# A change to a kernel

A Trainium2 kernel in Tile. Each change is traced through the code before it is run; then its result is given, and at the end why.

## The inputs

From the reference program:

~~~python
kernel_name = 'mk_flamingo_gated_d1_seqx_r2_0bf9e9'
~~~

The reference program's inputs, by name, type and shape:

~~~text
x: float32 [16, 256, 1024]
ctx_512: float32 [16, 256, 256]
g_xattn: float32 [1]
g_ffn: float32 [1]
L0_ffn_w_cls: float32 [64, 1024]
L0_ffn_bias: float32 [64]
L0_ffn_w_gate_up: float32 [32, 1024, 1024]
L0_ffn_w_down: float32 [32, 512, 1024]
~~~

## The kernel

This version passes the check below.

~~~python
import math
from contextlib import ExitStack
import concourse.bacc as bacc
import concourse.bass as bass
import concourse.tile as tile
from concourse import bass_utils, mybir
from concourse._compat import with_exitstack
F16 = mybir.dt.float16
F32 = mybir.dt.float32
I32 = mybir.dt.int32
AF = mybir.ActivationFunctionType
ALU = mybir.AluOpType
AX = mybir.AxisListType
PSUM = bass.MemoryType.PSUM
DRAM = bass.MemoryType.DRAM
P = 128
B, S, H = 16, 256, 1024
CT = 256
QH, KV, D, G = 32, 8, 32, 4
T = B * S
NT = T // P
E, Z, TOPK = 32, 32, 8
NE = E + Z
I = 512
CAP = 512
NB = CAP // P
HC = H // P
IC = I // P
ROW = H + E
WS = 64.0
EPS = 1e-5
@with_exitstack
def block_kernel(ctx, tc, x, ctxv, g_xattn, g_ffn, w_cls, bias, w_gu, w_dn, out, nb=B, moe=True, ne=E):
    nc = tc.nc
    xf = x.rearrange("b s h -> (b s) h")
    cp = ctx.enter_context(tc.tile_pool(name="cp", bufs=1))
    dp = ctx.enter_context(tc.tile_pool(name="dp", bufs=1, space=DRAM))
    xg = dp.tile([T + P, ROW], F32, name="xg")
    cum = dp.tile([E * NT, P], F32, name="cum")
    ones_f = cp.tile([P, P], F32, name="ones_f")
    nc.gpsimd.memset(ones_f, 1.0)
    ones_h = cp.tile([P, P], F16, name="ones_h")
    nc.gpsimd.memset(ones_h, 1.0)
    tri = cp.tile([P, P], F16, name="tri")
    nc.gpsimd.affine_select(tri, ones_h, pattern=[[1, P]], compare_op=ALU.is_ge,
                            fill=0.0, base=0, channel_multiplier=-1)
    ident = cp.tile([P, P], F16, name="ident")
    nc.gpsimd.affine_select(ident, tri, pattern=[[-1, P]], compare_op=ALU.is_ge,
                            fill=0.0, base=0, channel_multiplier=1)
    bias_b = cp.tile([P, NE], F32, name="bias_b")
    nc.sync.dma_start(bias_b, bias.rearrange("(o n) -> o n", o=1).to_broadcast([P, NE]))
    tg = cp.tile([P, 2], F32, name="tg")
    nc.sync.dma_start(tg[:, 0:1], g_xattn.rearrange("(o n) -> o n", o=1).to_broadcast([P, 1]))
    nc.sync.dma_start(tg[:, 1:2], g_ffn.rearrange("(o n) -> o n", o=1).to_broadcast([P, 1]))
    nc.scalar.activation(tg, tg, AF.Tanh)
    gscale = cp.tile([P, 1], F32, name="gscale")
    nc.vector.tensor_scalar_mul(gscale, tg[:, 1:2], 1.5)
    incl = cp.tile([P, E, NT + 1], F32, name="incl")
    nc.vector.memset(incl, 0.0)
    bcol = cp.tile([E, NT + 1], F32, name="bcol")
    nc.vector.memset(bcol, 0.0)
    sloti = cp.tile([P, NB], I32, name="sloti")
    nc.gpsimd.iota(sloti, pattern=[[P, NB]], base=0, channel_multiplier=1)
    slot = cp.tile([P, NB], F32, name="slot")
    nc.vector.tensor_copy(slot, sloti)
    erowi = cp.tile([P, E], I32, name="erowi")
    nc.gpsimd.iota(erowi, pattern=[[NT, E]], base=0, channel_multiplier=0)
    erow = cp.tile([P, E], F32, name="erow")
    nc.vector.tensor_copy(erow, erowi)
    wch = cp.tile([P, HC, NE], F16, name="wch")
    wcl = cp.tile([P, HC, NE], F16, name="wcl")
    with tc.tile_pool(name="wp", bufs=1) as wp:
        wc = wp.tile([NE, H], F32, name="wc")
        nc.sync.dma_start(wc, w_cls)
        h16 = wp.tile([NE, H], F16, name="h16")
        nc.scalar.mul(h16, wc, WS)
        l16 = wp.tile([NE, H], F16, name="l16")
        nc.vector.scalar_tensor_tensor(l16, wc, WS, h16, op0=ALU.mult, op1=ALU.subtract)
        nc.sync.dma_start_transpose(wch, h16)
        nc.sync.dma_start_transpose(wcl, l16)
        zt = wp.tile([P, ROW], F32, name="zt")
        nc.vector.memset(zt, 0.0)
        nc.sync.dma_start(xg[T:, :], zt)
        zf = wp.tile([P, H], F32, name="zf")
        nc.gpsimd.memset(zf, 0.0)
        nc.sync.dma_start(out[T:, :], zf)
    actx = ExitStack()
    p2 = actx.enter_context(tc.tile_pool(name="p2", bufs=2))
    p3 = actx.enter_context(tc.tile_pool(name="p3", bufs=3))
    p4 = actx.enter_context(tc.tile_pool(name="p4", bufs=4))
    ps_s = actx.enter_context(tc.tile_pool(name="ps_s", bufs=2, space=PSUM))
    ps_t = actx.enter_context(tc.tile_pool(name="ps_t", bufs=2, space=PSUM))
    ps_o = actx.enter_context(tc.tile_pool(name="ps_o", bufs=1, space=PSUM))
    ps_m = actx.enter_context(tc.tile_pool(name="ps_m", bufs=1, space=PSUM))
    atp = actx.enter_context(tc.tile_pool(name="atp", bufs=1))
    qsrcs, ksrcs, vs = [], [], []
    for i in range(3):
        vv = atp.tile([P, 2, KV, 2, D + 1], F16, name=f"vv{i}")
        nc.gpsimd.memset(vv[:, :, :, 0, D : D + 1], 1.0)
        nc.gpsimd.memset(vv[:, :, :, 1, D : D + 1], 0.0)
        vs.append(vv)
        if i == 2:
            continue
        ks = atp.tile([P, 2, KV, P], F16, name=f"ksrc{i}")
        nc.gpsimd.memset(ks[:, :, :, 96:128], 0.0)
        nc.gpsimd.memset(ks[:, :, :, 96:97], 1.0)
        ksrcs.append(ks)
        qs = atp.tile([P, QH, P], F16, name=f"qsrc{i}")
        nc.gpsimd.memset(qs[:, :, 96:128], 0.0)
        qsrcs.append(qs)
    def split_lo(eng, lo, full, hi):
        eng.tensor_sub(lo, full, hi)
    def rstd_of(mv, n, tagp):
        v = p3.tile([P, n], F32, tag=tagp + "v", name="v")
        nc.vector.tensor_scalar_add(v, mv[:, :, 1], EPS)
        y = p3.tile([P, n], F32, tag=tagp + "y", name="y")
        nc.vector.tensor_scalar(y.bitcast(I32), v.bitcast(I32), -0.5, float(0x5F3759DF),
                                op0=ALU.mult, op1=ALU.add)
        t = p3.tile([P, n], F32, tag=tagp + "t", name="t")
        for _ in range(4):
            nc.vector.scalar_tensor_tensor(t, y, -0.5, y, op0=ALU.mult, op1=ALU.mult)
            nc.vector.tensor_mul(t, t, v)
            nc.vector.scalar_tensor_tensor(y, t, 1.5, y, op0=ALU.add, op1=ALU.mult)
        nm = p3.tile([P, n], F32, tag=tagp + "m", name="nm")
        nc.vector.scalar_tensor_tensor(nm, mv[:, :, 0], -1.0, y, op0=ALU.mult, op1=ALU.mult)
        return y, nm
    def ln_stats(xt, tagp):
        st = p3.tile([P, 2, 2, 6], F32, tag=tagp + "st", name="st")
        mv = p3.tile([P, 2, 2], F32, tag=tagp + "mv", name="mv")
        for j in range(2):
            for c in range(2):
                nc.vector.bn_stats(st[:, j, c, :], xt[:, j, c * 512 : c * 512 + 512])
            nc.vector.bn_aggr(mv[:, j, :], st[:, j])
        return rstd_of(mv, 2, tagp)
    ISQ = 1.0 / math.sqrt(D)
    state = {}
    def stage_load(b):
        xt = p4.tile([P, 2, H], F32, tag="xt", name="xt")
        nc.sync.dma_start(xt, x[b].rearrange("(j p) h -> p j h", p=P))
        ct = p2.tile([P, 2, KV, D], F32, tag="ct", name="ct")
        nc.sync.dma_start(ct.rearrange("p j k d -> p j (k d)"), ctxv[b].rearrange("(j p) c -> p j c", p=P))
        ks = ksrcs[b % 2]
        vv = vs[b % 3]
        kT = p3.tile([P, KV, S], F16, tag="kT", name="kT")
        qT = p3.tile([P, QH, S], F16, tag="qT", name="qT")
        state[b] = dict(xt=xt, vv=vv, kT=kT, qT=qT)
        yield
        nc.scalar.copy(vv[:, :, :, 0, :D], ct)
        nc.vector.tensor_sub(vv[:, :, :, 1, :D], ct, vv[:, :, :, 0, :D])
        nc.vector.tensor_copy(ks[:, :, :, 0:32], vv[:, :, :, 0, :D])
        nc.vector.tensor_copy(ks[:, :, :, 32:64], vv[:, :, :, 0, :D])
        nc.vector.tensor_copy(ks[:, :, :, 64:96], vv[:, :, :, 1, :D])
        for j in range(2):
            nc.sync.dma_start_transpose(kT[:, :, j * P : j * P + P], ks[:, j].rearrange("p k c -> p (k c)"))
        yield
        r, nm = ln_stats(xt, "a")
        yield
        for j in range(2):
            xn = p2.tile([P, QH, D], F32, tag="xn", name="xn")
            nc.scalar.activation(xn.rearrange("p h d -> p (h d)"), xt[:, j], AF.Identity,
                                 bias=nm[:, j : j + 1], scale=r[:, j : j + 1])
            qs = qsrcs[j]
            nc.scalar.copy(qs[:, :, 0:32], xn)
            nc.vector.tensor_copy(qs[:, :, 64:96], qs[:, :, 0:32])
            split_lo(nc.gpsimd, qs[:, :, 32:64], xn, qs[:, :, 0:32])
            for c in range(4):
                nc.sync.dma_start_transpose(qT[:, c * 8 : c * 8 + 8, j * P : j * P + P],
                                            qs[:, c * 8 : c * 8 + 8, :].rearrange("p h c -> p (h c)"))
            yield
    def stage_max(b):
        s = state[b]
        qT, kT = s["qT"], s["kT"]
        for q in range(2):
            rm = p2.tile([P, 2, 16], F32, tag="rm", name="rm")
            for h2 in range(8):
                for j in range(2):
                    sc = ps_s.tile([P, 2, S], F32, tag="sc", name="sc")
                    for u in range(2):
                        h = 16 * q + 2 * h2 + u
                        nc.tensor.matmul(sc[:, u, :], qT[:96, h, j * P : j * P + P], kT[:96, h // G, :],
                                         start=True, stop=True)
                    nc.vector.reduce_max(rm[:, j, 2 * h2 : 2 * h2 + 2], sc, axis=AX.X)
                if h2 % 2 and h2 < 7:
                    yield
            rmh = p2.tile([P, 2, 16], F16, tag="rmh", name="rmh")
            nc.vector.tensor_scalar_mul(rmh, rm, -1.0)
            rmT = ps_m.tile([16, 2, P], F16, tag="m", name="rmT")
            for j in range(2):
                nc.tensor.transpose(rmT[:, j, :], rmh[:, j, :], ident)
            rmS = p2.tile([16, 2, P], F16, tag="rmS", name="rmS")
            nc.vector.tensor_copy(rmS, rmT)
            nc.sync.dma_start(qT[96:97, 16 * q : 16 * q + 16, :], rmS.rearrange("h j s -> h (j s)"))
            yield
    def stage_soft(b):
        s = state[b]
        qT, kT, vv, xt = s["qT"], s["kT"], s["vv"], s["xt"]
        def probs(c):
            ph = p3.tile([P, 2, G, S], F16, tag="ph", name="ph")
            pl = p3.tile([P, 2, G, S], F16, tag="pl", name="pl")
            for k in range(2):
                st = ps_t.tile([P, G, S], F32, tag="st", name="st")
                for u in range(2):
                    nc.tensor.matmul(st[:, 2 * u : 2 * u + 2, :], kT[:97, c, k * P : k * P + P],
                                     qT[:97, c * G + 2 * u : c * G + 2 * u + 2, :], start=True, stop=True)
                pf = p3.tile([P, G, S], F32, tag="pf", name="pf")
                nc.scalar.activation(pf, st, AF.Exp, scale=ISQ)
                nc.scalar.activation(ph[:, k], st, AF.Exp, scale=ISQ)
                split_lo(nc.gpsimd, pl[:, k], pf, ph[:, k])
            return ph, pl
        def values(c, ph, pl):
            o = ps_o.tile([P, 2, G, D + 1], F32, tag="o", name="o")
            for j in range(2):
                for g in range(G):
                    n = 0
                    for a, w in ((ph, 0), (ph, 1), (pl, 0)):
                        for k in range(2):
                            nc.tensor.matmul(o[:, j, g, :], a[:, k, g, j * P : j * P + P], vv[:, k, c, w, :],
                                             start=n == 0, stop=n == 5)
                            n += 1
            rc = p3.tile([P, 2, G], F32, tag="rc", name="rc")
            nc.vector.reciprocal(rc, o[:, :, :, D])
            nc.vector.tensor_scalar_mul(rc, rc, tg[:, 0:1])
            t1 = p3.tile([P, 2, G, D], F32, tag="t1", name="t1")
            nc.vector.tensor_mul(t1, o[:, :, :, :D], rc.unsqueeze(3).to_broadcast([P, 2, G, D]))
            cs = slice(c * P, c * P + P)
            nc.gpsimd.tensor_add(xt[:, :, cs], xt[:, :, cs], t1.rearrange("p j g d -> p j (g d)"))
        prev = None
        for c in range(KV):
            cur = probs(c)
            if prev:
                values(c - 1, *prev)
            prev = cur
            yield
        values(KV - 1, *prev)
        nc.sync.dma_start(out[b * S : b * S + S, :].rearrange("(j p) h -> p j h", p=P), xt)
    def stage_route(b):
        x1 = state[b]["xt"]
        r2, nm2 = ln_stats(x1, "b")
        yield
        for j in range(2):
            t = 2 * b + j
            xn = p2.tile([P, H], F32, tag="xn", name="xn2")
            nc.scalar.activation(xn, x1[:, j], AF.Identity, bias=nm2[:, j : j + 1], scale=r2[:, j : j + 1])
            rw = p2.tile([P, ROW], F32, tag="row", name="row")
            row = rw.bitcast(F16)
            nc.scalar.copy(row[:, :H], xn)
            split_lo(nc.vector, row[:, H : 2 * H], xn, row[:, :H])
            hT = p2.tile([P, 2 * HC, P], F16, tag="hT", name="hT")
            for u in range(2):
                nc.sync.dma_start_transpose(hT[:, u * HC : u * HC + HC, :], row[:, u * H : u * H + H])
            yield
            lg = ps_m.tile([P, NE], F32, tag="m", name="lg")
            n = 0
            for c in range(HC):
                for a, w in ((hT[:, c], wch), (hT[:, c], wcl), (hT[:, HC + c], wch)):
                    nc.tensor.matmul(lg, a, w[:, c, :], start=n == 0, stop=n == 3 * HC - 1)
                    n += 1
            mx = p3.tile([P, 1], F32, tag="mx", name="mx")
            nc.vector.reduce_max(mx, lg, axis=AX.X)
            nc.vector.tensor_scalar_mul(mx, mx, -1.0 / WS)
            sc = p3.tile([P, NE], F32, tag="scr", name="scr")
            se = p3.tile([P, 1], F32, tag="se", name="se")
            nc.scalar.activation(sc, lg, AF.Exp, bias=mx, scale=1.0 / WS, accum_out=se)
            nc.vector.reciprocal(se, se)
            nc.vector.tensor_scalar_mul(sc, sc, se)
            zz = p3.tile([P, NE], F32, tag="zz", name="zz")
            nc.vector.tensor_add(zz, sc, bias_b)
            m8 = p3.tile([P, 8], F32, tag="m8", name="m8")
            nc.vector.max(m8, zz)
            zr = p3.tile([P, NE], F32, tag="zr", name="zr")
            nc.vector.match_replace(zr, m8, zz, -3e38)
            mk = p3.tile([P, NE], F16, tag="mk", name="mk")
            nc.vector.tensor_tensor(mk, zr, zz, op=ALU.not_equal)
            nc.vector.tensor_mul(sc, sc, mk)
            sm = p3.tile([P, 2], F32, tag="sm", name="sm")
            nc.vector.reduce_sum(sm[:, 0:2], sc.rearrange("p (a e) -> p a e", a=2), axis=AX.X)
            f = p3.tile([P, 2], F32, tag="f", name="f")
            nc.vector.tensor_add(f[:, 0:1], sm[:, 0:1], sm[:, 1:2])
            nc.vector.tensor_scalar_add(f[:, 0:1], f[:, 0:1], 1e-20)
            nc.vector.reciprocal(f[:, 0:1], f[:, 0:1])
            nc.vector.scalar_tensor_tensor(f[:, 1:2], sm[:, 1:2], 1.5, f[:, 0:1], op0=ALU.mult, op1=ALU.mult)
            nc.vector.tensor_scalar_add(f[:, 1:2], f[:, 1:2], 1.0)
            nc.vector.scalar_tensor_tensor(f[:, 0:1], f[:, 0:1], gscale, f[:, 1:2], op0=ALU.mult, op1=ALU.mult)
            nc.vector.tensor_scalar(rw[:, H:], sc[:, :E], f[:, 0:1], 1.0 / WS,
                                    op0=ALU.mult, op1=ALU.mult)
            nc.sync.dma_start(xg[t * P : t * P + P, :], rw)
            cT = ps_m.tile([E, P], F32, tag="m", name="cT")
            nc.tensor.matmul(cT, mk[:, :E], tri, start=True, stop=True)
            cS = p3.tile([E, P], F32, tag="cS", name="cS")
            nc.vector.tensor_scalar_add(cS, cT, bcol[:, t : t + 1])
            nc.vector.tensor_copy(bcol[:, t + 1 : t + 2], cS[:, P - 1 : P])
            nc.sync.dma_start(cum.rearrange("(e j) p -> e j p", j=NT)[:, t, :], cS)
            tt = ps_m.tile([P, E], F32, tag="m", name="tt")
            nc.tensor.matmul(tt, ones_h, mk[:, :E], start=True, stop=True)
            nc.vector.tensor_add(incl[:, :, t + 1], incl[:, :, t], tt)
            yield
    for b in range(-2, nb + 1):
        work = []
        if 0 <= b < nb:
            work.append(stage_soft(b))
        if 0 <= b + 1 < nb:
            work.append(stage_max(b + 1))
        if 0 <= b + 2 < nb:
            work.append(stage_load(b + 2))
        if 0 <= b - 1 < nb:
            work.append(stage_route(b - 1))
        while work:
            work = [w for w in work if next(w, 1) is None]
    actx.close()
    if not moe:
        return
    wp = ctx.enter_context(tc.tile_pool(name="wpool", bufs=2))
    sp = ctx.enter_context(tc.tile_pool(name="stage", bufs=2))
    xp = ctx.enter_context(tc.tile_pool(name="xpool", bufs=2))
    rp = ctx.enter_context(tc.tile_pool(name="rpool", bufs=3))
    ap = ctx.enter_context(tc.tile_pool(name="apool", bufs=1))
    tp = ctx.enter_context(tc.tile_pool(name="tpool", bufs=2))
    ps_g = ctx.enter_context(tc.tile_pool(name="ps_g", bufs=2, space=PSUM))
    ps_y = ctx.enter_context(tc.tile_pool(name="ps_y", bufs=2, space=PSUM))
    jt = cp.tile([P, NB, E], F32, name="jt")
    for bk in range(NB):
        cmp = tp.tile([P, E, NT], F16, tag="cmp", name="cmp", bufs=1)
        nc.vector.tensor_scalar(cmp, incl[:, :, 1:], slot[:, bk : bk + 1], None, op0=ALU.is_le)
        nc.vector.reduce_sum(jt[:, bk], cmp, axis=AX.X)
    nc.vector.tensor_scalar_min(jt, jt, float(NT - 1))
    ridx = cp.tile([P, NB, E], I32, name="ridx")
    nc.vector.tensor_add(ridx, jt, erow.unsqueeze(1).to_broadcast([P, NB, E]))
    ex = {}
    def find(e):
        cg = tp.tile([P, NB, P], F32, tag="cg", name="cg", bufs=1)
        for bk in range(NB):
            nc.gpsimd.indirect_dma_start(
                out=cg[:, bk], out_offset=None, in_=cum,
                in_offset=bass.IndirectOffsetOnAxis(ap=ridx[:, bk, e : e + 1], axis=0),
                bounds_check=E * NT - 1, oob_is_err=False)
        nc.vector.tensor_tensor(cg, cg, slot.unsqueeze(2).to_broadcast([P, NB, P]), op=ALU.is_le)
        tk = tp.tile([P, NB], F32, tag="tk", name="tk")
        nc.vector.reduce_sum(tk, cg, axis=AX.X)
        nc.vector.scalar_tensor_tensor(tk, jt[:, :, e], float(P), tk, op0=ALU.mult, op1=ALU.add)
        pd = tp.tile([P, NB], F32, tag="pd", name="pd")
        nc.vector.tensor_scalar(pd, tk, float(T), slot[:, 0:1], op0=ALU.is_ge, op1=ALU.mult)
        ti = tp.tile([P, NB], I32, tag="ti", name="ti", bufs=3)
        nc.vector.tensor_add(ti, tk, pd)
        ex[e] = dict(ti=ti)
    def fetch(e, n):
        s = ex[e]
        xT = xp.tile([P, 2 * HC, CAP], F16, tag="xT", name="xT")
        sw = tp.tile([P, NB], F32, tag="sw", name="sw", bufs=3)
        s.update(xT=xT, sw=sw)
        for bk in range(n):
            g = rp.tile([P, ROW], F32, tag="g", name="g")
            nc.gpsimd.indirect_dma_start(
                out=g, out_offset=None, in_=xg,
                in_offset=bass.IndirectOffsetOnAxis(ap=s["ti"][:, bk : bk + 1], axis=0),
                bounds_check=T + P - 1, oob_is_err=False)
            nc.vector.tensor_copy(sw[:, bk : bk + 1], g[:, H + e : H + e + 1])
            gh = g.bitcast(F16)
            for u in range(2):
                nc.sync.dma_start_transpose(xT[:, u * HC : u * HC + HC, bk * P : bk * P + P],
                                            gh[:, u * H : u * H + H])
    def load(e):
        st = []
        for q in range(2):
            t = sp.tile([P, HC, 2, 256], F32, tag="st", name="stg")
            for a in range(2):
                nc.sync.dma_start(t[:, :, a, :], w_gu[e].rearrange("(c p) f -> p c f", p=P)[
                    :, :, a * I + q * 256 : a * I + q * 256 + 256])
            st.append(t.rearrange("p c a f -> p (c a f)"))
        t = sp.tile([P, IC, H], F32, tag="st", name="std")
        nc.sync.dma_start(t, w_dn[e].rearrange("(c p) h -> p c h", p=P))
        st.append(t.rearrange("p c h -> p (c h)"))
        ex[e]["st"] = st
    def convert(e):
        s = ex[e]
        hi, lo = [], []
        s["hi"], s["lo"] = hi, lo
        for q in range(3):
            tag = "wd" if q == 2 else f"wg{q}"
            h = wp.tile([P, 4096], F16, tag=tag + "h", name="wh")
            l = wp.tile([P, 4096], F16, tag=tag + "l", name="wl")
            hi.append(h)
            lo.append(l)
            for k in range(4):
                cs = slice(k * 1024, k * 1024 + 1024)
                src = s["st"][q][:, cs]
                nc.scalar.mul(h[:, cs], src, WS)
                nc.vector.scalar_tensor_tensor(l[:, cs], src, WS, h[:, cs], op0=ALU.mult, op1=ALU.subtract)
                yield
    def expert(e, n, side):
        s = ex[e]
        N = n * P
        xT = s["xT"]
        wh = [w.rearrange("p (c a f) -> p c a f", c=HC, a=2) for w in s["hi"][:2]]
        wl = [w.rearrange("p (c a f) -> p c a f", c=HC, a=2) for w in s["lo"][:2]]
        dh = s["hi"][2].rearrange("p (c h) -> p c h", c=IC)
        dl = s["lo"][2].rearrange("p (c h) -> p c h", c=IC)
        ah = ap.tile([P, IC, CAP], F16, tag="ah", name="ah")
        al = ap.tile([P, IC, CAP], F16, tag="al", name="al")
        for j in range(IC):
            gu = []
            for a in range(2):
                g = ps_g.tile([P, CAP], F32, tag=f"g{a}", name="g")
                fs = slice((j % 2) * P, (j % 2) * P + P)
                m = 0
                for c in range(HC):
                    for w, u in ((wh, 0), (wh, 1), (wl, 0)):
                        nc.tensor.matmul(g[:, :N], w[j // 2][:, c, a, fs], xT[:, u * HC + c, :N],
                                         start=m == 0, stop=m == 3 * HC - 1)
                        m += 1
                gu.append(g)
            sl = tp.tile([P, CAP], F32, tag="sl", name="sl")
            nc.scalar.activation(sl[:, :N], gu[0][:, :N], AF.Silu, scale=1.0 / WS)
            nc.vector.scalar_tensor_tensor(sl[:, :N], gu[1][:, :N], 1.0 / WS, sl[:, :N], op0=ALU.mult, op1=ALU.mult)
            nc.vector.tensor_copy(ah[:, j, :N], sl[:, :N])
            split_lo(nc.vector, al[:, j, :N], sl[:, :N], ah[:, j, :N])
            next(side, None)
            next(side, None)
            next(side, None)
        for bk in range(n):
            bs = slice(bk * P, bk * P + P)
            y = ps_y.tile([P, 2, 512], F32, tag="y", name="y")
            m = 0
            for c in range(IC):
                for a, w in ((ah, dh), (ah, dl), (al, dh)):
                    for hf in range(2):
                        nc.tensor.matmul(y[:, hf], a[:, c, bs], w[:, c, hf * 512 : hf * 512 + 512],
                                         start=m == 0, stop=m == 3 * IC - 1)
                    m += 1
            ys = tp.tile([P, H], F32, tag="ys", name="ys")
            nc.scalar.activation(ys[:, :512], y[:, 0], AF.Copy, scale=s["sw"][:, bk : bk + 1])
            nc.vector.tensor_scalar_mul(ys[:, 512:], y[:, 1], s["sw"][:, bk : bk + 1])
            nc.gpsimd.indirect_dma_start(
                out=out, out_offset=bass.IndirectOffsetOnAxis(ap=s["ti"][:, bk : bk + 1], axis=0),
                in_=ys, in_offset=None, compute_op=ALU.add)
        for _ in side:
            pass
    find(0)
    load(0)
    fetch(0, NB)
    for _ in convert(0):
        pass
    for e in range(ne):
        nxt = iter(())
        if e + 1 < ne:
            find(e + 1)
            load(e + 1)
            fetch(e + 1, NB)
            nxt = convert(e + 1)
        expert(e, NB, nxt)
        del ex[e]
def kernel(x, ctx_512, g_xattn, g_ffn, L0_ffn_w_cls, L0_ffn_bias, L0_ffn_w_gate_up, L0_ffn_w_down, nb=B, moe=True, ne=E):
    arrays = {
        "x": x, "ctx_512": ctx_512, "g_xattn": g_xattn, "g_ffn": g_ffn, "w_cls": L0_ffn_w_cls,
        "bias": L0_ffn_bias, "w_gate_up": L0_ffn_w_gate_up, "w_down": L0_ffn_w_down,
    }
    nc = bacc.Bacc("TRN2", target_bir_lowering=False, num_devices=1)
    ap = {k: nc.dram_tensor(k, v.shape, F32, kind="ExternalInput").ap() for k, v in arrays.items()}
    out = nc.dram_tensor("out", (T + P, H), F32, kind="ExternalOutput").ap()
    with tile.TileContext(nc) as tc:
        block_kernel(tc, ap["x"], ap["ctx_512"], ap["g_xattn"], ap["g_ffn"], ap["w_cls"], ap["bias"],
                     ap["w_gate_up"], ap["w_down"], out, nb=nb, moe=moe, ne=ne)
    res = bass_utils.run_bass_kernel_spmd(nc, [arrays], core_ids=[0])
    return res.results[0]["out"][:T].reshape(B, S, H)
~~~

## The check

Each version is built for the chip and then run in the instruction-level simulator with its race detector on. The run must end, and the outputs must be finite and agree with the reference within bounds. A version can fail by a data race, a semaphore race, a deadlock, NaN or inf, wrong values, a read of memory that it has not written, or a refusal by the build. The simulator fills memory that was never written with NaN and refuses most reads of bytes that still belong to an earlier tile. Tile gives a tile its slot at its first write; tiles of one tag take their slots in the order in which the code first writes them, while other ready work may be reordered; a deadlock over slots is found when the kernel is built.

## Change 1, to the kernel above

~~~diff
--- before.py
+++ after.py
@@ -35,19 +35,19 @@
     xf = x.rearrange("b s h -> (b s) h")
     cp = ctx.enter_context(tc.tile_pool(name="cp", bufs=1))
     dp = ctx.enter_context(tc.tile_pool(name="dp", bufs=1, space=DRAM))
+    actx = ExitStack()
+    atp = actx.enter_context(tc.tile_pool(name="atp", bufs=1))
     xg = dp.tile([T + P, ROW], F32, name="xg")
     cum = dp.tile([E * NT, P], F32, name="cum")
-    ones_f = cp.tile([P, P], F32, name="ones_f")
-    nc.gpsimd.memset(ones_f, 1.0)
-    ones_h = cp.tile([P, P], F16, name="ones_h")
+    ones_h = atp.tile([P, P], F16, name="ones_h")
     nc.gpsimd.memset(ones_h, 1.0)
-    tri = cp.tile([P, P], F16, name="tri")
+    tri = atp.tile([P, P], F16, name="tri")
     nc.gpsimd.affine_select(tri, ones_h, pattern=[[1, P]], compare_op=ALU.is_ge,
                             fill=0.0, base=0, channel_multiplier=-1)
-    ident = cp.tile([P, P], F16, name="ident")
+    ident = atp.tile([P, P], F16, name="ident")
     nc.gpsimd.affine_select(ident, tri, pattern=[[-1, P]], compare_op=ALU.is_ge,
                             fill=0.0, base=0, channel_multiplier=1)
-    bias_b = cp.tile([P, NE], F32, name="bias_b")
+    bias_b = atp.tile([P, NE], F32, name="bias_b")
     nc.sync.dma_start(bias_b, bias.rearrange("(o n) -> o n", o=1).to_broadcast([P, NE]))
     tg = cp.tile([P, 2], F32, name="tg")
     nc.sync.dma_start(tg[:, 0:1], g_xattn.rearrange("(o n) -> o n", o=1).to_broadcast([P, 1]))
@@ -57,7 +57,7 @@
     nc.vector.tensor_scalar_mul(gscale, tg[:, 1:2], 1.5)
     incl = cp.tile([P, E, NT + 1], F32, name="incl")
     nc.vector.memset(incl, 0.0)
-    bcol = cp.tile([E, NT + 1], F32, name="bcol")
+    bcol = atp.tile([E, NT + 1], F32, name="bcol")
     nc.vector.memset(bcol, 0.0)
     sloti = cp.tile([P, NB], I32, name="sloti")
     nc.gpsimd.iota(sloti, pattern=[[P, NB]], base=0, channel_multiplier=1)
@@ -67,8 +67,8 @@
     nc.gpsimd.iota(erowi, pattern=[[NT, E]], base=0, channel_multiplier=0)
     erow = cp.tile([P, E], F32, name="erow")
     nc.vector.tensor_copy(erow, erowi)
-    wch = cp.tile([P, HC, NE], F16, name="wch")
-    wcl = cp.tile([P, HC, NE], F16, name="wcl")
+    wch = atp.tile([P, HC, NE], F16, name="wch")
+    wcl = atp.tile([P, HC, NE], F16, name="wcl")
     with tc.tile_pool(name="wp", bufs=1) as wp:
         wc = wp.tile([NE, H], F32, name="wc")
         nc.sync.dma_start(wc, w_cls)
@@ -84,7 +84,6 @@
         zf = wp.tile([P, H], F32, name="zf")
         nc.gpsimd.memset(zf, 0.0)
         nc.sync.dma_start(out[T:, :], zf)
-    actx = ExitStack()
     p2 = actx.enter_context(tc.tile_pool(name="p2", bufs=2))
     p3 = actx.enter_context(tc.tile_pool(name="p3", bufs=3))
     p4 = actx.enter_context(tc.tile_pool(name="p4", bufs=4))
@@ -92,7 +91,6 @@
     ps_t = actx.enter_context(tc.tile_pool(name="ps_t", bufs=2, space=PSUM))
     ps_o = actx.enter_context(tc.tile_pool(name="ps_o", bufs=1, space=PSUM))
     ps_m = actx.enter_context(tc.tile_pool(name="ps_m", bufs=1, space=PSUM))
-    atp = actx.enter_context(tc.tile_pool(name="atp", bufs=1))
     qsrcs, ksrcs, vs = [], [], []
     for i in range(3):
         vv = atp.tile([P, 2, KV, 2, D + 1], F16, name=f"vv{i}")
@@ -310,7 +308,7 @@
     if not moe:
         return
     wp = ctx.enter_context(tc.tile_pool(name="wpool", bufs=2))
-    sp = ctx.enter_context(tc.tile_pool(name="stage", bufs=2))
+    sp = ctx.enter_context(tc.tile_pool(name="stage", bufs=3))
     xp = ctx.enter_context(tc.tile_pool(name="xpool", bufs=2))
     rp = ctx.enter_context(tc.tile_pool(name="rpool", bufs=3))
     ap = ctx.enter_context(tc.tile_pool(name="apool", bufs=1))
@@ -319,45 +317,63 @@
     ps_y = ctx.enter_context(tc.tile_pool(name="ps_y", bufs=2, space=PSUM))
     jt = cp.tile([P, NB, E], F32, name="jt")
     for bk in range(NB):
-        cmp = tp.tile([P, E, NT], F16, tag="cmp", name="cmp", bufs=1)
+        cmp = tp.tile([P, E, NT], F16, tag="cg", name="cmp")
         nc.vector.tensor_scalar(cmp, incl[:, :, 1:], slot[:, bk : bk + 1], None, op0=ALU.is_le)
         nc.vector.reduce_sum(jt[:, bk], cmp, axis=AX.X)
     nc.vector.tensor_scalar_min(jt, jt, float(NT - 1))
     ridx = cp.tile([P, NB, E], I32, name="ridx")
     nc.vector.tensor_add(ridx, jt, erow.unsqueeze(1).to_broadcast([P, NB, E]))
+    nbf = cp.tile([1, NB, E], F32, name="nbf")
+    for bk in range(1, NB):
+        nc.vector.tensor_scalar(nbf[:, bk], incl[0:1, :, NT], float(bk * P), None, op0=ALU.is_gt)
+    nbi = cp.tile([1, E], I32, name="nbi")
+    nc.vector.tensor_add(nbf[:, 0], nbf[:, 1], nbf[:, 2])
+    nc.vector.tensor_add(nbi, nbf[:, 0], nbf[:, 3])
+    ET = mybir.EngineType
+    def switch(e, engines):
+        v = nc.values_load(nbi[0:1, e : e + 1], engines=engines, min_val=0, max_val=NB - 1)
+        return tc.Switch({k: v for k in engines}, NB)
     ex = {}
-    def find(e):
-        cg = tp.tile([P, NB, P], F32, tag="cg", name="cg", bufs=1)
+    def seek(e):
+        cg = tp.tile([P, NB, P], F32, tag="cg", name="cg")
         for bk in range(NB):
             nc.gpsimd.indirect_dma_start(
                 out=cg[:, bk], out_offset=None, in_=cum,
                 in_offset=bass.IndirectOffsetOnAxis(ap=ridx[:, bk, e : e + 1], axis=0),
                 bounds_check=E * NT - 1, oob_is_err=False)
+        ex[e] = dict(cg=cg)
+    def find(e):
+        cg = ex[e]["cg"]
         nc.vector.tensor_tensor(cg, cg, slot.unsqueeze(2).to_broadcast([P, NB, P]), op=ALU.is_le)
         tk = tp.tile([P, NB], F32, tag="tk", name="tk")
         nc.vector.reduce_sum(tk, cg, axis=AX.X)
         nc.vector.scalar_tensor_tensor(tk, jt[:, :, e], float(P), tk, op0=ALU.mult, op1=ALU.add)
         pd = tp.tile([P, NB], F32, tag="pd", name="pd")
         nc.vector.tensor_scalar(pd, tk, float(T), slot[:, 0:1], op0=ALU.is_ge, op1=ALU.mult)
-        ti = tp.tile([P, NB], I32, tag="ti", name="ti", bufs=3)
+        ti = tp.tile([P, NB], I32, tag="ti", name="ti", bufs=4)
         nc.vector.tensor_add(ti, tk, pd)
-        ex[e] = dict(ti=ti)
-    def fetch(e, n):
+        ex[e]["ti"] = ti
+    def fetch(e):
         s = ex[e]
         xT = xp.tile([P, 2 * HC, CAP], F16, tag="xT", name="xT")
         sw = tp.tile([P, NB], F32, tag="sw", name="sw", bufs=3)
         s.update(xT=xT, sw=sw)
-        for bk in range(n):
-            g = rp.tile([P, ROW], F32, tag="g", name="g")
-            nc.gpsimd.indirect_dma_start(
-                out=g, out_offset=None, in_=xg,
-                in_offset=bass.IndirectOffsetOnAxis(ap=s["ti"][:, bk : bk + 1], axis=0),
-                bounds_check=T + P - 1, oob_is_err=False)
-            nc.vector.tensor_copy(sw[:, bk : bk + 1], g[:, H + e : H + e + 1])
-            gh = g.bitcast(F16)
-            for u in range(2):
-                nc.sync.dma_start_transpose(xT[:, u * HC : u * HC + HC, bk * P : bk * P + P],
-                                            gh[:, u * H : u * H + H])
+        for arm in switch(e, (ET.Pool, ET.SP)):
+            gs = []
+            for bk in range(arm + 1):
+                g = rp.tile([P, ROW], F32, tag="g", name="g")
+                nc.gpsimd.indirect_dma_start(
+                    out=g, out_offset=None, in_=xg,
+                    in_offset=bass.IndirectOffsetOnAxis(ap=s["ti"][:, bk : bk + 1], axis=0),
+                    bounds_check=T + P - 1, oob_is_err=False)
+                gh = g.bitcast(F16)
+                for u in range(2):
+                    nc.sync.dma_start_transpose(xT[:, u * HC : u * HC + HC, bk * P : bk * P + P],
+                                                gh[:, u * H : u * H + H])
+                gs.append(g)
+                if bk >= 1:
+                    nc.gpsimd.tensor_copy(sw[:, bk - 1 : bk], gs[bk - 1][:, H + e : H + e + 1])
+            nc.gpsimd.tensor_copy(sw[:, arm : arm + 1], gs[arm][:, H + e : H + e + 1])
     def load(e):
         st = []
         for q in range(2):
@@ -370,16 +386,18 @@
         nc.sync.dma_start(t, w_dn[e].rearrange("(c p) h -> p c h", p=P))
         st.append(t.rearrange("p c h -> p (c h)"))
         ex[e]["st"] = st
+    def convert_tiles(e):
+        s = ex[e]
+        s["hi"], s["lo"] = [], []
+        for q in range(3):
+            tag = "wd" if q == 2 else "wg"
+            n = 2 if q == 2 else 3
+            s["hi"].append(wp.tile([P, 4096], F16, tag=tag + "h", name="wh", bufs=n))
+            s["lo"].append(wp.tile([P, 4096], F16, tag=tag + "l", name="wl", bufs=n))
     def convert(e):
         s = ex[e]
-        hi, lo = [], []
-        s["hi"], s["lo"] = hi, lo
         for q in range(3):
-            tag = "wd" if q == 2 else f"wg{q}"
-            h = wp.tile([P, 4096], F16, tag=tag + "h", name="wh")
-            l = wp.tile([P, 4096], F16, tag=tag + "l", name="wl")
-            hi.append(h)
-            lo.append(l)
+            h, l = s["hi"][q], s["lo"][q]
             for k in range(4):
                 cs = slice(k * 1024, k * 1024 + 1024)
                 src = s["st"][q][:, cs]
@@ -434,19 +452,28 @@
                 in_=ys, in_offset=None, compute_op=ALU.add)
         for _ in side:
             pass
+    COMPUTE = (ET.PE, ET.Activation, ET.DVE, ET.Pool)
+    seek(0)
     find(0)
     load(0)
-    fetch(0, NB)
+    fetch(0)
+    seek(1)
+    find(1)
+    seek(2)
+    convert_tiles(0)
     for _ in convert(0):
         pass
     for e in range(ne):
-        nxt = iter(())
         if e + 1 < ne:
-            find(e + 1)
             load(e + 1)
-            fetch(e + 1, NB)
-            nxt = convert(e + 1)
-        expert(e, NB, nxt)
+            fetch(e + 1)
+            convert_tiles(e + 1)
+        if e + 2 < ne:
+            find(e + 2)
+        if e + 3 < ne:
+            seek(e + 3)
+        for arm in switch(e, COMPUTE):
+            expert(e, arm + 1, convert(e + 1) if e + 1 < ne else iter(()))
         del ex[e]
 def kernel(x, ctx_512, g_xattn, g_ffn, L0_ffn_w_cls, L0_ffn_bias, L0_ffn_w_gate_up, L0_ffn_w_down, nb=B, moe=True, ne=E):
     arrays = {
~~~

### Trace

1. Hunks in order.
- Setup: `actx` and `atp` open early. `ones_f` goes; `ones_h`, `tri`, `ident`, `bias_b`, `bcol`, `wch`, `wcl` move from `cp` to `atp`.
- Stage pool: `stage` goes from 2 to 3 buffers.
- `cmp` takes tag `cg` with 2 buffers. New `nbf`, `nbi`, `switch`. `find` splits into `seek` and `find`; `ti` gets 4 buffers.
- `fetch` becomes four arms on Pool and SP, with the `sw` copies on GpSimd.
- `convert_tiles` creates the weight tiles. Tags `wg0*` and `wg1*` merge into `wgh` and `wgl`, 3 buffers each; `wdh` and `wdl` keep 2.
- Main loop: `expert` runs in four arms of `switch(e, COMPUTE)`, each arm holding its own `convert(e + 1)`.

2. Moved constants: is anything read after `actx.close()`? `ident` is read in `stage_max`; `tri`, `ones_h`, `bias_b`, `bcol`, `wch`, `wcl` are read in `stage_route`. All run before the close. Of the SBUF tiles made before it, the code after it reads `incl`, `slot`, `erow`, `tg` and `gscale` at most, and these stay in `cp`. `ones_f` had no reader. This closes.

3. The block count. `incl[0:1, :, NT]` is the total count per expert, equal on every partition because it comes from the `ones_h` matmul. `nbf[:, 1..3]` are written by the comparisons with 128, 256 and 384; `nbf[:, 0]` is written by the add before `nbi` reads it. For count 300 the flags are 1, 1, 0, so `nbi` is 2 and arm 2 runs 3 blocks, covering 384 slots. For count 0 arm 0 runs one block of padding rows, and `ti` points at rows T+p, which `zt` cleared. A count of 128 gives 0 and one block. Values are 0 to 3, within `max_val=NB - 1`. All operands are in SBUF on partition 0.

4. Lookup pipeline. Before the loop: `seek(0)`, `find(0)`, `seek(1)`, `find(1)`, `seek(2)`. Trip 0 runs `find(2)`, `seek(3)`; trip 15 runs `find(17)`, `seek(18)`; trip 28 runs `find(30)`, `seek(31)`; trip 29 runs `find(31)`. Each `find` has its `cg`. With 2 `cg` slots the older one is read by `find` before a third is needed. `cmp` is 32·32·2 = 2048 bytes, equal to `cg` at 4·128·4. `ti` live at once: e, e+1, e+2, within 4.

5. `fetch` arms. Arm 3 creates four `g` tiles on 3 slots. `gs[0]` is last read by the `sw` copy issued at bk=1 and by its transposes, so the fourth tile at bk=3 finds a slot whose readers all stand earlier in that same arm. Each arm creates its own `g` tiles, so no other arm refers to them. GpSimd reads and writes SBUF only, which is legal. `sw` columns 0..arm are written, and `expert` with `arm + 1` blocks reads exactly those; `xT` is read only up to `:N`. The same `nbi` value drives both switches.

6. Space in phase two, bytes per partition.
- `cp`: 32+32+4224+32+32+128+128+512+512+512+128 = 6272.
- `wpool`: 6·8192 + 4·8192 = 81920.
- `stage`: 3·16384 = 49152. `xpool`: 32768. `rpool`: 3·4224 = 12672. `apool`: 8192.
- `tpool`: 4096+8192+4096+64+64+128+96 = 16736.
- Sum: 207712. The Trainium skill's SBUF page gives 224 KiB active less 16 KiB of scratch, about 208 KiB. It fits with about 5,100 to spare.

7. `stage` slots: three tiles for `load(e + 1)`, written before the switch on e and read by the converts in its arms. `load(e + 2)` comes after the whole switch, so all readers stand before it. `wd`: expert e holds one slot, e+1 takes the other, and e−1's readers lie in the preceding switch. `xT` behaves likewise with 2.

8. `wgh` slots. Each expert has two tiles, q=0 and q=1, and the tag has 3 slots. Before the loop `convert(0)` writes A0 (q=0) in slot 0 and A1 (q=1) in slot 1. In trip 0 `convert_tiles(1)` creates B0 and B1 outside the switch, but the slot is given at first write, and `nc.scalar.mul(h[:, cs], src, WS)` stands inside the arm.

9. Arm 0 of trip 0. After j=0 three side steps write B0 pieces 0 to 2 into slot 2. After j=1 come B0 piece 3 and then B1 pieces 0 and 1. B1 needs a fourth slot while A0, A1 and B0 hold three. Within arm 0 alone, A0 has had its last read: `w[j // 2]` is index 0 for j=0,1 and index 1 afterwards. So a straight-line version would free A0 exactly here.

10. Is A0 free, though? The loop `for arm in switch(e, COMPUTE): expert(e, arm + 1, ...)` traces `expert` four times on the same `ex[0]["hi"]`. A0 is therefore also read by the j=0 and j=1 matmuls of arms 1, 2 and 3, all traced after arm 0. Tile's release of a tile depends on all of its accessors, so A0's release waits for reads in arm 3.

11. Can the scheduler place arm 3's reads before B1's first write in arm 0? A conditional block is scheduled as a discrete unit, and instructions inside it cannot be interleaved with those outside; arms 1 to 3 follow arm 0. B1's write in arm 0 needs A0's release; A0's release needs reads in arms 1 to 3; those need arm 0 completed, including B1's write. No other holder can go: A1 is read by j=2,3 in every arm, and B0 is read in trip 1. The cycle closes. `wgl` repeats it for the low tiles.

12. Does this depend on data or on reordering? No: the slot counts, the arms and each tile's readers are fixed at tracing, and trip 0 already has `e + 1 < ne`. Any special release per arm inside `tc.Switch` is in code not printed; the printed lines show one shared tile with accessors in four arms. Step 5's `g` tiles avoid this because each arm makes its own.

13. Remaining places. `apool`, `ps_g`, `ps_y`, `sl` and `ys` are created anew per arm, so their readers stay in one arm. The engines of `expert` (PE, Activation, DVE, Pool) are all in `COMPUTE`; those of `fetch` are Pool and SP. No further fault is seen.

14. Weighing: the counts, space, operands and first reads hold. The fault expected first is the slot cycle on `wgh`, met at build on every schedule: 3 buffers with a release needed in the middle of arm 0 for a tile that later arms still read. The forecast is a deadlock found at build; the doubt left is how unseen `Switch` code treats releases.

Verdict before the run: it deadlocks (chance of passing: 27 in 100).

### Result

The version deadlocked.

~~~text
DeadlockException: Deadlock detected!
Tile wh_15517 (needed by I-15676, InstActivation from kernel.py::404) is waiting for a slot of tag 'wgh' of pool 'wpool' (bufs=3); all of that tag's slots are held by wh_15393, wh_15395, wh_15515.
If the tiles on a line above must be live at the same time, raise bufs= for their tag or give some of them another tag.
  line 486, in kernel: with tile.TileContext(nc) as tc:
~~~

## Trying a fix

Steps 8 to 11 found this: `wh_15517` is B1, first written at line 404, and `wh_15393`, `wh_15395`, `wh_15515` are likely A0, A1, B0 on the 3 `wgh` slots. A fourth buffer overruns step 6's spare bytes, about 5,100; B1's write must follow the switch, for `wgl` too.

~~~diff
--- before.py
+++ after.py
@@ -395,7 +395,7 @@
             s["hi"].append(wp.tile([P, 4096], F16, tag=tag + "h", name="wh", bufs=n))
             s["lo"].append(wp.tile([P, 4096], F16, tag=tag + "l", name="wl", bufs=n))
-    def convert(e):
+    def convert(e, qs=(0, 1, 2)):
         s = ex[e]
-        for q in range(3):
+        for q in qs:
             h, l = s["hi"][q], s["lo"][q]
             for k in range(4):
@@ -474,5 +474,8 @@
             seek(e + 3)
         for arm in switch(e, COMPUTE):
-            expert(e, arm + 1, convert(e + 1) if e + 1 < ne else iter(()))
+            expert(e, arm + 1, convert(e + 1, (0, 2)) if e + 1 < ne else iter(()))
+        if e + 1 < ne:
+            for _ in convert(e + 1, (1,)):
+                pass
         del ex[e]
 def kernel(x, ctx_512, g_xattn, g_ffn, L0_ffn_w_cls, L0_ffn_bias, L0_ffn_w_gate_up, L0_ffn_w_down, nb=B, moe=True, ne=E):
~~~

Inside each switch only A0, A1 and B0 hold the three slots; B1 comes after every arm has read A0, and the next expert's first tile takes A1's slot. `wd` still needs two slots, `stage` three, and space is unchanged. The third conversion is no longer spread through `expert`. The remaining risk is a later fault in the arms, such as a release or race across `tc.Switch`, that the deadlock hid. Chance of passing: 72 in 100.

The patched version passed the check.

The pass confirms that the patch cures the fault for the check; the patched version was not run on a chip. `wgl` was not tested apart. Given up: the four q=1 pieces, which the try calls the third conversion, are no longer issued inside `expert`. "must follow the switch" is too strong: with one buffer fewer in `rpool` and one each for `ys`, `sl` and `cg`, about 17,500 bytes would be free for the 16384 of two more slots, untried.

## Why change 1 failed

By Tile's rules a release waits for all of a tile's accessors, and a conditional block is scheduled as one unit. So A0, which every arm reads, cannot give up its slot in the middle of arm 0, where B1's first write needs it. The passing kernel was protected by `tag = "wd" if q == 2 else f"wg{q}"`, with two slots for each tag, and by having no switch.

On a chip. The build stops while the instructions are being ordered, so no program exists and nothing reaches a chip.

The trace in hindsight. The forecast was right. Steps 8 to 11 decided it, and they hold.

Step 12 left open a special release per arm inside the unprinted `tc.Switch`; the first result settles that none saved this tile. The `wgl` cycle of step 11 was not reported by that run. In the patched version both second tiles are first written after the switch, when no arm still has to read the old pair.

To carry over. When a loop body moves into switch arms, or a tag used in such arms gets fewer slots, check whether any tile first written inside an arm needs a slot whose holder is also read in later arms; such a slot cannot free mid-arm.
